# A change to a kernel

A Trainium2 kernel in raw Bass. Each change is traced through the code before it is run; then its result is given, and at the end why.

## The inputs

The reference program's inputs, by name, type and shape:

~~~text
L0_attn_x: float32 [4, 512, 128]
L0_attn_WQ: float32 [128, 128]
L0_attn_WK: float32 [128, 128]
L0_attn_WV: float32 [128, 128]
L0_attn_WO: float32 [128, 128]
L0_ffn_Wr: float32 [128, 8]
L0_ffn_W1: float32 [8, 128, 512]
L0_ffn_b1: float32 [8, 512]
L0_ffn_W2: float32 [8, 512, 128]
L0_ffn_b2: float32 [8, 128]
L1_attn_ln1_g: float32 [128]
L1_attn_ln1_b: float32 [128]
L1_attn_Wq: float32 [128, 1024]
L1_attn_bq: float32 [1024]
L1_attn_Wk: float32 [128, 1024]
L1_attn_bk: float32 [1024]
L1_attn_Wv: float32 [128, 1024]
L1_attn_bv: float32 [1024]
L1_attn_Wg: float32 [128, 1024]
L1_attn_bg: float32 [1024]
L1_attn_decay_logit: float32 [16]
L1_attn_Wo: float32 [1024, 128]
L1_attn_bo: float32 [128]
L1_attn_ln2_g: float32 [128]
L1_attn_ln2_b: float32 [128]
L1_attn_W1: float32 [128, 512]
L1_attn_b1: float32 [512]
L1_attn_W2: float32 [512, 128]
L1_attn_b2: float32 [128]
L1_ffn_w1_w: float32 [512, 128]
L1_ffn_w1_s: float32 [512]
L1_ffn_w2_w: float32 [512, 128]
L1_ffn_w2_s: float32 [512]
L1_ffn_h1_w: float32 [512, 512]
L1_ffn_h1_s: float32 [512]
L1_ffn_h2_w: float32 [512, 512]
L1_ffn_h2_s: float32 [512]
L1_ffn_w3_w: float32 [128, 512]
L1_ffn_w3_s: float32 [128]
~~~

## The kernel

This version passes the check below. Parts that the changes do not touch are left out, as marked.

~~~python
from contextlib import ExitStack
import concourse.bass as bass
from concourse import mybir
ALU = mybir.AluOpType
ACT = mybir.ActivationFunctionType
AXX = mybir.AxisListType.X
F32 = mybir.dt.float32
F32R = mybir.dt.float32r
BF16 = mybir.dt.bfloat16
U32 = mybir.dt.uint32
P = 128
NB = 4
TB = 4
SEQ = TB * P
NT = NB * TB
H = 16
DK = P // H
NG = 4
E = 8
TOPK = 2
CAP = int(NB * SEQ * 1.25 / E)
SLOTS = TOPK * CAP
ST = SLOTS // P
HALF = SLOTS // 2
FF = 4
LF = 8
EPS = 1e-5
DUMP = E * SLOTS
NEG = -1e30
NW = NB * NG
KC = [(0,), (1,), (2, 3)]
NK = len(KC)
NKU = 4 * NK
ROWB = 3
KEYB = 3
# ... lines 36 to 42 stand in the diff
_at = 0
for _name, _n in COLS:
# ... lines 45 to 49 left out
def _ring():
    at = {("q", 0): 0, ("k", 0): 1}
    for G in range(NW):
# ... lines 53 to 58 left out
def _turns():
    at = {}
    for w in range(NW):
        before, g = w // NG - 1, w % NG
# ... lines 63 to 94 left out
def build(nc, d):
    ctx = ExitStack()
    with ctx:
        def sb(name, shape, dt=F32):
            return ctx.enter_context(nc.sbuf_tensor(name, shape, dt))
        def sem(name):
            return ctx.enter_context(nc.semaphore(name))
        def right(name, shape, dt=F32):
            return ctx.enter_context(nc.sbuf_tensor(name, shape, dt, side="right"))
        ps = ctx.enter_context(nc.psum_tensor("ps", [P, 8, 512], F32))
        X = sb("X", [P, NT, P])
        const = sb("const", [P, N_CONST])
        cols = sb("cols", [P, N_COLS])
        rows = sb("rows", [P, len(ROWS), P])
        ident = const[:, 0:P]
        tri_f = const[:, 2 * P:3 * P]
# ... lines 111 to 116 stand in the diff
        onesb = sb("onesb", [P, P], BF16)
        mhalf = sb("mhalf", [P, NT])
# ... lines 119 to 130 left out
        OG = sb("OG", [P, SEQ])
        OT = sb("OT", [P, SEQ])
# ... lines 133 to 135 left out
        rstd = sb("rstd", [P, 4])
        stats1 = sb("stats1", [P, 4, 6])
# ... lines 138 to 151 stand in the diff
        top = sb("top", [P, TB, 8])
        topi = sb("topi", [P, TB, 8], U32)
# ... lines 154 to 160 left out
        sel = sb("sel", [P, 8, 8])
        keep = sb("keep", [P, 2 * NT])
# ... lines 163 to 178 stand in the diff
            wv = early("wv", [P, P])
            mask4 = early("mask4", [P, 4, P], F32R)
            HL = early("HL", [P, 2, 2, SEQ], F32R)
            QS = early("QS", [P, 2, SEQ], F32R)
            QM = early("QM", [P, 2, SEQ], F32R)
            KP = early("KP", [P, 3, TB, 4, P], F32R)
            MX = early("MX", [P, TB, 4, 32], F32R)
            xnT = early("xnT", [P, NB * SEQ])
            V = early("V", [P, TB * H, 32])
            VR = early("VR", [P, NT, P])
        wide = ("Wv", "Wk", "Wg", "Wq")
        narrow = ("W1", "w1_w", "w2_w")
        square = ("h1_w", "h2_w")
        high = {n: right("high_" + n, [P, LF * P], F32R) for n in wide}
        low = {n: right("low_" + n, [P, LF * P], F32R) for n in wide}
        high.update({n: right("high_" + n, [P, FF * P], F32R) for n in narrow})
        low.update({n: right("low_" + n, [P, FF * P], F32R) for n in narrow})
        high.update({n: right("high_" + n, [P, FF, FF * P], F32R) for n in square})
        low.update({n: right("low_" + n, [P, FF, FF * P], F32R) for n in square})
        with ExitStack() as experts:
            def middle(name, shape, dt=F32):
# ... lines 200 to 206 stand in the diff
            HT = middle("HT", [P, 2, FF, SLOTS])
            whole = {n: middle("whole_" + n, [P, LF * P]) for n in wide}
            whole.update({n: middle("whole_" + n, [P, FF * P]) for n in narrow})
            whole.update({n: middle("whole_" + n, [P, FF, FF * P]) for n in square})
        wqp = VR[:, NT - 1, :]
        wkp = VR[:, NT - 2, :]
        first_k = low["Wv"][:, 0:SEQ]
        nm0 = VR[:, NT - 3, 0:NT]
        nmr0 = VR[:, NT - 3, NT:2 * NT]
# ... lines 216 to 223 left out
        vs = sb("vs", [P, 2, SEQ])
        gs = sb("gs", [P, 2, SEQ])
        qp = sb("qp", [P, 2, SEQ])
        G = sb("G", [P, 2, 2 * TB, P])
        ubo = sb("ubo", [P, TB, P])
        u = xnL
        rx = xn2T[:, :].rearrange("p (t n) -> p t n", n=P)
        kv = OG[:, :]
        turned_full = OT[:, :]
# ... lines 233 to 240 stand in the diff
        wqk_in = sem("wqk_in")
        w0_in = sem("w0_in")
# ... lines 243 to 257 left out
        zero_set, mhalf_set, ones_set, kp_set = sem("zero_set"), sem("mhalf_set"), sem("ones_set"), sem("kp_set")
# ... lines 259 to 272 left out
        zeroed, scattered = sem("zeroed"), sem("scattered")
        ew_in = [sem(f"ew_in{s}") for s in range(2)]
        xs_in = [sem(f"xs_in{s}") for s in range(2)]
        xt_full, xt_high, xt_done = sem("xt_full"), sem("xt_high"), sem("xt_done")
        ew_high, ew_low = sem("ew_high"), sem("ew_low")
# ... lines 278 to 285 stand in the diff
        nearly_sent = sem("nearly_sent")
# ... lines 287 to 289 left out
        combined = sem("combined")
# ... lines 291 to 304 left out
        bank = [ps[:, i, :] for i in range(8)]
# ... lines 306 to 310 left out
        def _(sp):
# ... lines 312 to 318 left out
                sp.dma_start(t[:, :], d[n]).then_inc(w0_in, 16)
# ... lines 320 to 326 stand in the diff
                sp.wait_ge(zero_set, 1)
                sp.dma_start(qk_dram[b, 0, :, 24:32, :], zero[:, 0:SEQ]).then_inc(pads_out[b], 16)
                sp.wait_ge(ones_set, 1)
                sp.dma_start(qk_dram[b, 1, :, 24:32, :], ones).then_inc(pads_out[b], 16)
            def store_planes(b):
                sp.wait_ge(parts, 2 * b + 1)
                for c in (0, 2):
                    sp.dma_start(qk_dram[b, 0, :, 8 * c:8 * c + 8, :], HL[:, 0, 0, :].bitcast(F32)).then_inc(q_planes, 16)
                sp.wait_ge(halves, 2 * b + 1)
                sp.dma_start(qk_dram[b, 0, :, 8:16, :], HL[:, 0, 1, :].bitcast(F32)).then_inc(q_planes, 16)
                sp.wait_ge(parts, 2 * b + 2)
                for c in (0, 1):
                    sp.dma_start(qk_dram[b, 1, :, 8 * c:8 * c + 8, :], HL[:, 1, 0, :].bitcast(F32)).then_inc(k_planes, 16)
                sp.wait_ge(halves, 2 * b + 2)
                sp.dma_start(qk_dram[b, 1, :, 16:24, :], HL[:, 1, 1, :].bitcast(F32)).then_inc(k_planes, 16)
            def pad(G):
                b, g = G // NG, G % NG
                if g == 0 or G == 1:
                    sp.wait_ge(pads_out[b], 32)
                    sp.wait_ge(q_planes, 48 * (b + 1))
                if G >= 2:
                    sp.wait_ge(tp_free, TURNS["max", G - 2] + 1)
                sp.dma_start(QS[:, G % 2, :].bitcast(F32),
                             qk_dram[b, 0, 4 * g:4 * g + 4].rearrange("h r n -> (h r) n")).then_inc(qs_in[G % 2], 16)
                if g == 0 or G == 1:
                    sp.wait_ge(k_planes, 48 * (b + 1))
                if G < 3:
                    sp.wait_ge(kp_set, G + 1)
                else:
                    sp.wait_ge(ts_full, NKU * (G - 2))
                for i in range(4):
                    sp.dma_start(KP[32 * i:32 * i + 32, G % 3, :, i, :].bitcast(F32), qk_dram[b, 1, 4 * g + i]).then_inc(kp_in[G % 3], 16)
            store_pads(0)
            store_planes(0)
            pad(1)
            for b in range(1, NB):
# ... lines 363 to 377 stand in the diff
                sp.wait_ge(y_full, x + 1)
                sp.dma_start(W1[:, s, :], d["eW1"][bass.ts(x, P), :]).then_inc(ew_in[s], 16)
                sp.dma_start(W2[:, s, :, :], d["eW2"][bass.ts(x, FF * P), :]
# ... lines 381 to 392 stand in the diff
                else:
                    sp.dma_start(whole[n][:, :], d[n]).then_inc(whole_in[k], 16)
            sp.wait_ge(pv_done, NW * TB)
            load_weights(0, 0)
            load_weights(1, 1)
            for e in range(E):
                sp.dma_start(eb2[:, e, :], d["eb2"][e].partition_broadcast(P)).then_inc(eb2_in, 16)
            sp.wait_ge(scattered, 16 * TOPK * NT)
            load_rows(0, 0)
            load_rows(1, 1)
            for n in wide:
                load_whole(n, 0)
# ... lines 405 to 411 stand in the diff
                    for n in narrow:
                        load_whole(n, 1)
# ... lines 414 to 419 stand in the diff
                             yo[:, :, :]).then_inc(out_done, 16)
            sp.wait_ge(out_done, 16 * NB)
        @block.gpsimd
        def _(g):
# ... lines 424 to 426 left out
            g.memset(zero[:, :], 0.0).then_inc(zero_set, 1)
            g.memset(ones, 1.0).then_inc(ones_set, 1)
            g.wait_ge(mhalf_set, 1)
            def first_rsqrt(i, c):
                g.wait_ge(var0, i + 1)
                g.tensor_tensor(rstd0[:, c], veps0[:, c], mhalf[:, c], ALU.pow).then_inc(rs0, 1)
# ... lines 433 to 437 left out
            g.tensor_tensor(nmr0[:, TB:NT], nm0[:, TB:NT], rstd0[:, TB:NT], ALU.mult).then_inc(rs0, 1)
# ... lines 439 to 449 left out
            def scatter(b, pairs):
# ... lines 451 to 453 left out
                for n in pairs:
                    if b == NB - 1 and n % TB == 0:
                        g.wait_ge(pos_last, n // TB + 1)
# ... lines 457 to 463 stand in the diff
                g.tensor_tensor(rstd[:, c], veps[:, c], mhalf[:, c], ALU.pow).then_inc(rs_last, 1)
# ... lines 465 to 470 left out
            for w in range(NW):
                before, at = w // NG - 1, w % NG
                select(w, 0)
                if at == 0 and before > 0:
                    scatter(before - 1, range(2, 4))
                if at == 1 and before >= 0:
                    rsqrt(varA, rsA, before + 1)
                select(w, 1)
                if at == 0 and before > 0:
                    scatter(before - 1, range(4, 6))
                select(w, 2)
                if at == 0 and before > 0:
# ... lines 483 to 489 stand in the diff
            scatter(NB - 2, range(4, 7))
            last_rsqrt(1)
            scatter(NB - 2, range(7, 8))
# ... lines 493 to 508 stand in the diff
            def add_bo(c):
                g.wait_ge(u_done, c + 1)
                g.tensor_tensor(ubo[:, :, :], u[:, :, :],
                                rows[:, ROW["bo"]:ROW["bo"] + 1, :].to_broadcast([P, TB, P]), ALU.add).then_inc(ubo_done, 1)
            def add_b2(c):
                xc = X[:, c * TB:(c + 1) * TB, :]
                g.wait_ge(u_done, c + 1)
                g.tensor_tensor(xc, xc, rows[:, ROW["b2"]:ROW["b2"] + 1, :].to_broadcast([P, TB, P]),
                                ALU.add).then_inc(xb_done, 1)
            def low_half(n, halves_of):
# ... lines 519 to 541 stand in the diff
                    rsqrt1(c + 1)
                rsqrt(varC, rsC, 2 * c + 1)
# ... lines 544 to 546 left out
                if c + 1 < NB:
                    add_bo(c + 1)
# ... lines 549 to 556 stand in the diff
            act.dma_start(cols[:, :], d["cols"]).then_inc(par_in, 16)
            act.wait_ge(par_in, 32)
            act.activation(identr[:, :], ident, ACT.Copy).then_inc(bfc, 1)
            act.activation(mask4[:, :, :], const[:, P:2 * P].rearrange("p (a n) -> p a n", a=1).to_broadcast([P, 4, P]),
# ... lines 561 to 564 left out
            def keep_x(b):
                act.wait_ge(tp0, b + 1)
                act.activation(xnT[:, b * SEQ:(b + 1) * SEQ], bank[4 + b % 2], ACT.Copy).then_inc(tc0, 1)
# ... lines 568 to 592 left out
            def split_v(b):
                act.wait_ge(pv_done, NG * TB * b)
# ... lines 595 to 662 left out
            act.wait_ge(pv_done, TB * (NW - 1) + 2)
            act.wait_ge(tp_full, TURNS["out", NW - 2] + 1)
# ... lines 665 to 669 left out
            act.wait_ge(pv_done, TB * NW)
# ... lines 671 to 680 left out
            def split_square(n, h):
                act.wait_ge(whole_in[2], 16 * len(square))
# ... lines 683 to 686 left out
            def round_rows(x):
                act.wait_ge(xt_full, x + 3)
                act.activation(XST[:, x % 2, 0, 0:512], bank[6], ACT.Copy)
                act.activation(XST[:, x % 2, 0, 512:SLOTS], bank[7][:, 0:P], ACT.Copy).then_inc(xt_high, 1)
            round_weights(0)
            round_rows(0)
            for x in range(E):
                s = x % 2
                for f in range(FF):
                    act.wait_ge(h_full, x * FF + f + 1)
                    at = COL["eb1"] + x * FF + f
                    act.activation(HT[:, s, f, :].rearrange("p (a n) -> p a n", a=2),
                                   ps[:, 2 * (f % 2):2 * (f % 2) + 2, 0:HALF], ACT.Gelu,
                                   bias=cols[:, at:at + 1]).then_inc(h_done, 1)
# ... lines 701 to 823 left out
        def _(v):
            v.sem_inc(xt_done, 1)
            v.sem_inc(h_done, 2)
            v.sem_inc(y_done, 1)
            v.sem_inc(y_full, 2)
# ... lines 829 to 836 left out
            def ln_stats(src, link, var_s):
# ... lines 838 to 845 left out
                v.tensor_scalar(veps[:, :], mv[:, :, 1], EPS, None, ALU.add).then_inc(var_s, 1)
# ... lines 847 to 859 left out
            def first_stats(ts):
# ... lines 861 to 873 left out
                v.tensor_scalar(veps0[:, c], mv0[:, c, 1], EPS, None, ALU.add).then_inc(var0, 1)
# ... lines 875 to 882 left out
            v.tensor_scalar(planes(wkp)[:, :, 2:3, :], of_heads(wk, 1), -1.0, None, ALU.mult).then_inc(wp_set, 1)
            v.tensor_copy(planes(wqp)[:, :, 0:3:2, :], of_heads(wq, 2))
            v.tensor_scalar(planes(wqp)[:, :, 1:2, :], of_heads(wq, 1), -1.0, None, ALU.mult).then_inc(wp_set, 1)
# ... lines 886 to 890 left out
            def add_low(n, dst, src, sign, done):
                v.wait_ge(par_in, 32)
                v.wait_ge(first_high, n)
                v.scalar_tensor_tensor(out=dst, in0=src, scalar=sign, in1=dst.bitcast(F32), op0=ALU.mult,
                                       op1=ALU.add).then_inc(done, 1)
# ... lines 896 to 927 left out
            def add_max(G):
                v.wait_ge(tp_full, TURNS["max", G] + 1)
                v.tensor_tensor(QM[:, G % 2, :], QS[:, G % 2, :].bitcast(F32), tp_bank, ALU.add).then_inc(tp_free, 1)
            def normalise(G):
# ... lines 932 to 936 left out
                v.tensor_tensor(
                    O[:, :, g * 32:(g + 1) * 32].rearrange("p t (i k) -> p t i k", k=DK), o[:, :, :, 0:DK],
                    rden[:, :].rearrange("p (t i a) -> p t i a", t=TB, a=1).to_broadcast([P, TB, 4, DK]),
                    ALU.mult).then_inc(tp_free, 1)
            def tail_of(b):
                link = Order(lT, NLT, b)
                def xt(t):
                    return X[:, bass.ds(b * TB + t, 1), :].rearrange("p a n -> p (a n)")
                def add():
                    v.wait_ge(tp_full, TURNS["wo", b] + 1)
                    xb = X[:, b * TB:(b + 1) * TB, :]
                    v.tensor_tensor(xb, tiles(tp_bank), xb, ALU.add).then_inc(tp_free, 1)
                def stats_():
                    v.wait_ge(tp_free, TURNS["wo", b] + 1)
# ... lines 951 to 956 stand in the diff
                    v.tensor_copy(lg[:, :, :], tp_bank[:, 0:TB * E].rearrange("p (t e) -> p t e", e=E)).then_inc(tp_free, 1)
# ... lines 958 to 975 left out
                def ranks():
                    v.wait_ge(tp_full, TURNS["ranks", b] + 1)
                    v.scalar_tensor_tensor(out=sel[:, :, :], in0=tp_bank[:, 0:64].rearrange("p (n e) -> p n e", e=8),
                                           scalar=float(CAP), in1=oh[:, :, :], op0=ALU.is_le, op1=ALU.mult)
                    v.tensor_tensor(rank[:, :, :].rearrange("p (t k) e -> p t (k e)", k=2),
                                    tp_bank[:, 0:64].rearrange("p (t n) -> p t n", n=16),
                                    slot_base.rearrange("p (a n) -> p a n", a=1).to_broadcast([P, TB, 16]),
                                    ALU.add).then_inc(tp_free, 1)
                def place():
                    kb = keep[:, 2 * TB * b:2 * TB * (b + 1)]
                    v.wait_ge(tp_free, TURNS["ranks", b] + 1)
                    v.tensor_reduce(kb, sel[:, :, :], AXX, ALU.add)
# ... lines 988 to 994 stand in the diff
                def count():
                    link(v.tensor_reduce(here[:, :], oh[:, :, :].rearrange("p (t k) e -> p (k e) t", k=2), AXX, ALU.add))
                    link(v.tensor_tensor(seen[:, :], seen[:, :], here[:, :], ALU.add))
                    v.tensor_copy(seenb[:, :], seen[:, :])
                    assert link.k == NLT, link.k
                return add, stats_, norm, take_logits, choose, spread, ranks, place, count
# ... lines 1001 to 1004 left out
            for w in range(NW):
                b, g = w // NG, w % NG
                rows_next = w + 1 < NW
                if b and g == 0:
                    add, stats_, norm, take_logits, choose, spread, ranks, place, count = tail_of(b - 1)
# ... lines 1010 to 1045 left out
            def last_tail(h):
                b = NB - 1
                ts = (2 * h, 2 * h + 1)
                t2, n4 = slice(2 * h, 2 * h + 2), slice(4 * h, 4 * h + 4)
# ... lines 1050 to 1064 left out
                def add():
                    v.wait_ge(last_full[h], 3)
                    xb = X[:, b * TB + 2 * h:b * TB + 2 * h + 2, :]
                    v.tensor_tensor(xb, tiles(bank[h][:, 0:2 * P]), xb, ALU.add).then_inc(last_free[h], 1)
                    v.wait_ge(last_free[h], 3)
                    v.sem_inc(v_paced, 1)
                    for t in ts:
# ... lines 1072 to 1074 left out
                    for t in ts:
                        ins = v.bn_aggr(mv[:, t, :], stats[:, t, :])
# ... lines 1077 to 1082 stand in the diff
                                              ALU.subtract, ALU.mult)
                    ins.then_inc(xn_last, 1)
                def choose():
                    v.wait_ge(last_full[h], 5)
                    v.tensor_copy(lg[:, t2, :], bank[h][:, 0:2 * E].rearrange("p (t e) -> p t e", e=E)).then_inc(last_free[h], 1)
                    v.wait_ge(last_free[h], 5)
                    v.sem_inc(v_paced, 1)
                    for t in ts:
# ... lines 1091 to 1096 left out
                    v.tensor_tensor(dl[:, TB * b + 2 * h:TB * b + 2 * h + 2], top[:, t2, 1], top[:, t2, 0], ALU.subtract).then_inc(dl_last, 1)
# ... lines 1098 to 1102 left out
                    v.tensor_copy(ohb[:, n4, :], oh[:, n4, :]).then_inc(oh_last, 1)
                def place():
# ... lines 1105 to 1107 left out
                    v.tensor_tensor(rank[:, n4, :].rearrange("p (t k) e -> p t (k e)", k=2),
                                    bank[h][:, 0:32].rearrange("p (t n) -> p t n", n=16),
                                    slot_base.rearrange("p (a n) -> p a n", a=1).to_broadcast([P, 2, 16]),
                                    ALU.add).then_inc(last_free[h], 1)
                    v.wait_ge(last_free[h], 6)
                    at = 2 * TB * b + 4 * h
                    kb = keep[:, at:at + 4]
                    v.tensor_reduce(kb, sel[:, n4, :], AXX, ALU.add)
                    step(v.tensor_tensor(rank[:, n4, :], rank[:, n4, :], oh[:, n4, :], ALU.mult))
                    step(v.tensor_reduce(pos[:, n4], rank[:, n4, :], AXX, ALU.add))
                    db = dump_row[:, at:at + 4]
# ... lines 1119 to 1125 stand in the diff
            heads1, add1, norm1, choose1, place1 = last_tail(1)
            heads0()
# ... lines 1128 to 1141 left out
            kb = keep[:, :].rearrange("p (t k) -> p t k", k=2)
            v.tensor_tensor(wb[:, :, 0], w1t[:, :], kb[:, :, 0], ALU.mult)
            gates(v.tensor_tensor(w1t[:, :], w1t[:, :], ex[:, :], ALU.mult))
            gates(v.tensor_tensor(wb[:, :, 1], w1t[:, :], kb[:, :, 1], ALU.mult))
            v.wait_ge(w1_in, 16 * 6)
            v.wait_ge(eb2_in, 16 * E)
            def store_rows(x, s):
                v.wait_ge(xt_high, x + 1)
                v.tensor_tensor(XST[:, s, 1, 0:512], bank[6], XST[:, s, 0, 0:512].bitcast(F32), ALU.subtract)
                v.tensor_tensor(XST[:, s, 1, 512:SLOTS], bank[7][:, 0:P], XST[:, s, 0, 512:SLOTS].bitcast(F32),
                                ALU.subtract).then_inc(xt_done, 1)
# ... lines 1153 to 1162 stand in the diff
                v.wait_ge(w_high, k)
                v.tensor_tensor(low[n][:, :], whole[n][:, :], high[n][:, :].bitcast(F32), ALU.subtract).then_inc(w_low, 1)
            def split_square(n, h, k):
                v.wait_ge(w_high, k)
                part = slice(2 * h, 2 * h + 2)
                v.tensor_tensor(low[n][:, part, :], whole[n][:, part, :], high[n][:, part, :].bitcast(F32),
# ... lines 1169 to 1179 stand in the diff
                if x == 3:
                    for i, n in enumerate(narrow):
                        split_flat(n, len(wide) + 1 + i)
                if x >= 4:
                    split_square(square[(x - 4) // 2], x % 2, len(wide) + len(narrow) + x - 3)
            link = Order(lC, 0, 0)
            def tile_x(c, t):
# ... lines 1187 to 1197 stand in the diff
                                                     in1=tile_x(c, t), op0=ALU.mult, op1=ALU.add)
                    if h and k:
                        ins.then_inc(combined, 1)
                        v.wait_ge(combined, c + 1)
                    else:
                        link(ins)
            def both_variances(c):
                v.tensor_scalar(veps1[:, 0, c], mv1[:, c, 1], EPS, None, ALU.add)
                return v.tensor_scalar(veps1[:, 1, c], mv1[:, c, 1], 1.0 + EPS, EPS * EPS, ALU.mult, ALU.add)
# ... lines 1207 to 1229 left out
            def attend_state(c, f):
# ... lines 1231 to 1233 left out
                v.scalar_tensor_tensor(out=kv, in0=bank[1], scalar=cols[:, COL["bk"] + f:COL["bk"] + f + 1],
                                       in1=vs[:, s, :], op0=ALU.add, op1=ALU.mult).then_inc(k_done, 1)
# ... lines 1236 to 1238 left out
                v.tensor_tensor_scan(st, decay[:, f:f + 1].to_broadcast([P, SEQ]), kv, 0.0,
                                     ALU.mult, ALU.add).then_inc(st_done, 1)
            def attend_out(c, f):
# ... lines 1242 to 1244 left out
                v.scalar_tensor_tensor(out=qp[:, s, :], in0=gs[:, s, :], scalar=1.0, in1=qp[:, s, :],
                                       op0=ALU.add, op1=ALU.mult).then_inc(qg_done, 1)
                v.wait_ge(st_done, n + 1)
                v.wait_ge(qg_done, n + 1)
                v.scalar_tensor_tensor(out=oT[:, f, :], in0=qp[:, s, :], scalar=0.0625, in1=st,
                                       op0=ALU.mult, op1=ALU.mult).then_inc(o_ready, 1)
# ... lines 1251 to 1253 left out
            def residual(c):
# ... lines 1255 to 1257 left out
                v.tensor_tensor(ubo[:, :, :], tiles(bank[5]), ubo[:, :, :], ALU.add).then_inc(row_done, 1)
# ... lines 1259 to 1261 left out
                v.tensor_tensor(rx, ubo[:, :, :], X[:, c * TB:(c + 1) * TB, :], ALU.add).then_inc(rx_done, 1)
            def residual_apply(c):
                ln_apply(lambda t: ubo[:, t, :], lambda t: xn[:, t, :], rsC, 2 * c + 1, xnC)
            def second(c):
# ... lines 1266 to 1268 left out
                v.tensor_tensor(X[:, c * TB:(c + 1) * TB, :], tiles(bank[5]), rx, ALU.add).then_inc(row_done, 1)
# ... lines 1270 to 1273 left out
            def gated(b, f):
# ... lines 1275 to 1277 left out
                v.scalar_tensor_tensor(out=hF[:, f, :], in0=bank[(7, 1, 3, 7)[f]],
                                       scalar=cols[:, COL["w2_s"] + f:COL["w2_s"] + f + 1],
                                       in1=hF[:, f, :], op0=ALU.mult, op1=ALU.mult).then_inc(a_done, 1)
# ... lines 1281 to 1296 left out
            def result(c):
# ... lines 1298 to 1301 left out
                v.tensor_tensor(yo, tiles(bank[5]), rows[:, ROW["w3_s"]:ROW["w3_s"] + 1, :].to_broadcast([P, TB, P]),
                                ALU.mult).then_inc(row_done, 1)
                v.wait_ge(row_done, row + 1)
                v.tensor_tensor(yo, yo, X[:, c * TB:(c + 1) * TB, :], ALU.add).then_inc(y_out, 1)
# ... lines 1306 to 1375 left out
        def _(pe):
            pe.wait_ge(zero_set, 1)
# ... lines 1378 to 1405 left out
            def row_scores(G, u):
                to = one_bank(u, G)
# ... lines 1408 to 1420 left out
            def key_scores(w, n):
# ... lines 1422 to 1426 left out
                for j in KC[c]:
                    at = OFF[j] - OFF[KC[c][0]]
# ... lines 1429 to 1496 left out
            pe.matmul(bank[3], wkp, xnT[:, 0:SEQ], start=True, stop=True).then_inc(first_full, 1)
            pe.wait_ge(wp_set, 2)
            pe.matmul(bank[7], wqp, xnT[:, 0:SEQ], start=True, stop=True).then_inc(first_full, 1)
# ... lines 1500 to 1649 left out
            pe.wait_ge(tp_free, len(TURNS))
            def turn_rows(x, s, n):
# ... lines 1652 to 1658 stand in the diff
                pe.wait_ge(ew_low, x + 1)
                for f in range(FF):
                    pe.wait_ge(h_done, x * FF + f + 1)
                    cs = slice(f * P, (f + 1) * P)
                    for a in range(2):
                        to, c = ps[:, 2 * (f % 2) + a, 0:HALF], slice(a * HALF, (a + 1) * HALF)
                        pe.matmul(to, W1H[:, 0, cs], XST[:, s, 0, c], start=True, stop=False)
                        pe.matmul(to, W1H[:, 1, cs], XST[:, s, 0, c], start=False, stop=False)
                        mm = pe.matmul(to, W1H[:, 0, cs], XST[:, s, 1, c], start=False, stop=True)
                    mm.then_inc(h_full, 1)
                if following:
                    turn_rows(x + 1, 1 - s, n + s)
                pe.wait_ge(ew_in[s], n * 32)
                pe.wait_ge(h_done, x * FF + FF + 2)
                pe.wait_ge(y_done, x + 1)
                for j in range(ST):
# ... lines 1675 to 1681 stand in the diff
                    pe.matmul(tiles(bank[0]), identr[:, :], spare, start=True, stop=True)
            pe.wait_ge(nearly_sent, 1)
            stay_awake(20)
            turn_rows(0, 0, 1)
            for x in range(E):
# ... lines 1687 to 1693 stand in the diff
                pe.wait_ge(t_done, n)
                for t in range(TB):
                    mm = pe.transpose(bank[4][:, t * P:(t + 1) * P], src[:, t, :], ident)
# ... lines 1697 to 1699 left out
            def turn_residual(c):
                turn("x2", c, xn, xnC, 2 * c + 1)
# ... lines 1702 to 1788 left out
            def hidden(what, b, f, name, src, high_ready, low_ready):
# ... lines 1790 to 1792 left out
                to = bank[6 + n % 2]
                for c in range(FF):
                    pe.wait_ge(high_ready, b * FF + c + 1)
                    pe.matmul(to, high[name][:, c, cs], src[:, c, 0, :], start=(c == 0), stop=False)
                    pe.matmul(to, low[name][:, c, cs], src[:, c, 0, :], start=False, stop=False)
                for c in range(FF):
                    pe.wait_ge(low_ready, b * FF + c + 1)
                    mm = pe.matmul(to, high[name][:, c, cs], src[:, c, 1, :], start=False, stop=(c == FF - 1))
                mm.then_inc(hid_full, 1)
            def first_hidden(b, f):
                if f == 0:
                    pe.wait_ge(a_done, b * FF + FF)
# ... lines 1805 to 1811 stand in the diff
                mm = pe.transpose(bank[6][:, t * P:(t + 1) * P], xp[:, t, :], ident)
            mm.then_inc(t_half, 1)
            pe.wait_ge(xp_done, 1)
            for t in (2, 3):
                mm = pe.transpose(bank[4][:, (t - 2) * P:(t - 1) * P], xp[:, t, :], ident)
# ... lines 1817 to 1866 left out
def shape_constants():
# ... lines 1868 to 1874 left out
    at = 3 * P
    for k in range(TOPK):
        for e in range(E):
            c[:, at + k * E + e] = e * SLOTS + k * CAP - 1
    at += 16
    for t in range(NT):
        for k in range(TOPK):
            c[:, at + 2 * t + k] = DUMP + k * NT * P + t * P + i
# ... lines 1883 to 1888 stand in the diff
    c[:, at + 2] = plane == 3
    return c
def kernel(**inputs):
    import numpy as np
    import concourse.bacc as _bacc
    from concourse.bass_utils import run_bass_kernel_spmd as _run
    a = {k: np.asarray(v) for k, v in inputs.items()}
# ... lines 1896 to 1919 left out
~~~

## The check

Each version is built for the chip and then run in the instruction-level simulator with its race detector on. The run must end, and the outputs must be finite and agree with the reference within bounds. A version can fail by a data race, a semaphore race, a deadlock, NaN or inf, wrong values, a read of memory that it has not written, or a refusal by the build. The simulator fills memory that was never written with NaN and refuses most reads of bytes that still belong to an earlier tile.

## Change 1, to the kernel above

~~~diff
--- before.py
+++ after.py
@@ -36,7 +36,9 @@
 UNITS = [(1, 0), (1, 1), (2, 0), (2, 1), (0, 0), (2, 2), (3, 0), (3, 1), (3, 2), (3, 3)]
 PTW = 10 * P
 OFF = [sum(SEQ - i * P for i in range(j)) for j in range(TB + 1)]
-N_CONST = 3 * P + 16 + 2 * NT + 8 + 3
+N_CONST = 3 * P + 16 + 2 * NT + 8 + E * ST + ST + 3
+ROWN = P + 1
+SPILL = TOPK * NB * SEQ
 COLS = [("ln1_g", 1), ("ln1_b", 1), ("ln2_g", 1), ("ln2_b", 1), ("bq", LF), ("bk", LF), ("bv", LF), ("bg", LF),
         ("decay_logit", LF), ("b1", FF), ("w1_s", FF), ("w2_s", FF), ("h1_s", FF), ("h2_s", FF), ("eb1", E * FF)]
 COL = {}
@@ -111,6 +113,8 @@
         slot_base = const[:, 3 * P:3 * P + 16]
         dump_row = const[:, 3 * P + 16:3 * P + 16 + 2 * NT]
         iota8 = const[:, 3 * P + 16 + 2 * NT:3 * P + 24 + 2 * NT]
+        spill_row = const[:, N_CONST - 3 - ST - E * ST:N_CONST - 3 - ST]
+        plane_row = const[:, N_CONST - 3 - ST:N_CONST - 3]
         low_q, low_k, pad_k = (const[:, N_CONST - 3 + i:N_CONST - 2 + i] for i in range(3))
         identr = sb("identr", [P, P], F32R)
         trib = sb("trib", [P, P], BF16)
@@ -138,14 +142,12 @@
         mv1 = sb("mv1", [P, 4, 2])
         veps1 = sb("veps1", [P, 2, 4])
         rstd1 = sb("rstd1", [P, 2, 4])
-        xn = sb("xn", [P, TB, P])
-        stats0 = sb("stats0", [P, NT, 6])
-        mv0 = sb("mv0", [P, NT, 2])
-        veps0 = sb("veps0", [P, NT])
-        rstd0 = sb("rstd0", [P, NT])
-        xnL = sb("xnL", [P, TB, P])
+        xn_rows = sb("xn_rows", [P, TB, ROWN])
+        xn = xn_rows[:, :, 0:P]
+        xnL_rows = sb("xnL_rows", [P, TB, ROWN])
+        xnL = xnL_rows[:, :, 0:P]
         def normed(b):
-            return xnL if b == NB - 1 else xn
+            return xnL_rows if b == NB - 1 else xn_rows
         wr = sb("wr", [P, E])
         xn2T = sb("xn2T", [P, SEQ])
         lg = sb("lg", [P, TB, E])
@@ -163,16 +165,21 @@
         pos = sb("pos", [P, 8])
         pos2 = sb("pos2", [P, 8])
         posS = sb("posS", [P, 2, 8], U32)
-        posG = sb("posG", [P, 2 * NT], U32)
+        spill = sb("spill", [P, 2, ST])
+        rowS = sb("rowS", [P, 2, ST], U32)
         dl = sb("dl", [P, NT])
         ex = sb("ex", [P, NT])
         w1t = sb("w1t", [P, NT])
         wts = sb("wts", [P, 2 * NT])
-        zero = sb("zero", [P, 10 * P])
-        YS = zero[:, :].rearrange("p (s j n) -> p s j n", s=2, n=P)
+        zero = sb("zero", [P, 10 * ROWN])
+        YS = zero[:, 0:10 * P].rearrange("p (s j n) -> p s j n", s=2, n=P)
         with ExitStack() as attention:
             def early(name, shape, dt=F32):
                 return attention.enter_context(nc.sbuf_tensor(name, shape, dt))
+            stats0 = early("stats0", [P, NT, 6])
+            mv0 = early("mv0", [P, NT, 2])
+            veps0 = early("veps0", [P, NT])
+            rstd0 = early("rstd0", [P, NT])
             PT = early("PT", [P, 4, PTW])
             wq = early("wq", [P, P])
             wk = early("wk", [P, P])
@@ -200,7 +207,7 @@
                 return experts.enter_context(nc.sbuf_tensor(name, shape, dt))
             W1 = middle("W1", [P, 2, FF * P])
             W2 = middle("W2", [P, 2, FF, P])
-            XS = middle("XS", [P, 2, ST, P])
+            XS = middle("XS", [P, 2, ST, ROWN])
             XST = middle("XST", [P, 2, 2, SLOTS], F32R)
             W1H = middle("W1H", [P, 2, FF * P], F32R)
             eb2 = middle("eb2", [P, E, P])
@@ -233,8 +240,8 @@
         xp = O[:, :, :]
         yo = zero[:, 0:SEQ].rearrange("p (t n) -> p t n", n=P)
         st = zero[:, SEQ:2 * SEQ]
-        xs_dram = nc.dram_tensor("xs_dram", [DUMP + TOPK * NB * SEQ, P], F32, kind="Internal").ap()
-        ys_dram = nc.dram_tensor("ys_dram", [DUMP, P], F32, kind="Internal").ap()
+        xs_dram = nc.dram_tensor("xs_dram", [DUMP + TOPK * NB * SEQ, ROWN], F32, kind="Internal").ap()
+        ytok_dram = nc.dram_tensor("ytok_dram", [SPILL + DUMP, P], F32, kind="Internal").ap()
         qk_dram = nc.dram_tensor("qk_dram", [NB, 2, H, 32, SEQ], F32, kind="Internal").ap()
         x_in = [sem(f"x_in{b}") for b in range(NB)]
         par_in = sem("par_in")
@@ -278,8 +285,9 @@
         h_full, h_done = sem("h_full"), sem("h_done")
         y_full, y_done = sem("y_full"), sem("y_done")
         ys_out = [sem(f"ys_out{s}") for s in range(2)]
+        rows_set = sem("rows_set")
         rows_in = [sem(f"rows_in{t}") for t in range(TB)]
-        batch_in = [sem(f"batch_in{c}") for c in range(NB)]
+        batch_in = [None] + [sem(f"batch_in{c}") for c in range(1, NB)]
         eb2_in = sem("eb2_in")
         whole_in = [sem(f"whole_in{k}") for k in range(3)]
         w_high, w_low = sem("w_high"), sem("w_low")
@@ -320,7 +328,11 @@
             zv = xs_dram[0:DUMP, :].rearrange("(p r) n -> p (r n)", p=P)
             def clear_slots(i):
                 sp.wait_ge(zero_set, 1)
-                sp.dma_start(zv[:, i * 10 * P:(i + 1) * 10 * P], zero[:, :]).then_inc(zeroed, 16)
+                sp.dma_start(zv[:, i * 10 * ROWN:(i + 1) * 10 * ROWN], zero[:, :]).then_inc(zeroed, 16)
+            tv = ytok_dram[0:SPILL, :].rearrange("(p r) n -> p (r n)", p=P)
+            def clear_tokens(i):
+                sp.wait_ge(zero_set, 1)
+                sp.dma_start(tv[:, i * 8 * P:(i + 1) * 8 * P], zero[:, 0:8 * P]).then_inc(zeroed, 16)
             def load_rows_of(t, n):
                 sp.dma_start(t[:, :, :], d[n].rearrange("(f p) n -> p f n", p=P)).then_inc(w1_in, 16)
             def store_pads(b):
@@ -363,15 +375,16 @@
                 store_pads(b)
             for i, n in enumerate(("bo", "b2", "w3_s")):
                 sp.dma_start(rows[:, i, :], d[n].partition_broadcast(P)).then_inc(w1_in, 16)
-            for G in range(2, NW):
-                if G % NG == 3 and G // NG + 1 < NB:
-                    store_planes(G // NG + 1)
-                pad(G)
-                if G in (2, 3, 4, 5):
-                    clear_slots(G - 2)
-                elif G == 10:
+            for w in range(2, NW):
+                if w % NG == 3 and w // NG + 1 < NB:
+                    store_planes(w // NG + 1)
+                pad(w)
+                if w in (2, 3, 4, 5):
+                    clear_slots(w - 2)
+                    clear_tokens(w - 2)
+                elif w == 10:
                     load_rows_of(lwo, "Wo")
-                elif G == 12:
+                elif w == 12:
                     load_rows_of(lw2, "W2")
                     load_rows_of(fw3, "w3_w")
             def load_weights(x, s):
@@ -381,12 +394,23 @@
                              .rearrange("(f p) n -> p f n", p=P)).then_inc(ew_in[s], 16)
             def load_rows(x, s):
                 sp.wait_ge(xt_full, x + 1)
+                if x >= 2:
+                    sp.wait_ge(rows_set, 3 * (x - 1))
                 sp.dma_start(XS[:, s, :, :], xs_dram[bass.ts(x, SLOTS), :]
                              .rearrange("(j p) n -> p j n", p=P)).then_inc(xs_in[s], 16)
-            def send(x, s):
-                sp.wait_ge(y_done, x + 2)
-                sp.dma_start(ys_dram[bass.ts(x, SLOTS), :].rearrange("(j p) n -> p j n", p=P),
-                             YS[:, s, :, :]).then_inc(ys_out[s], 16)
+            of_tokens = ytok_dram[0:SPILL, :].rearrange("(k b t p) n -> b t p k n", k=2, b=NB, t=TB)
+            of_batch = ytok_dram[0:SPILL, :].rearrange("(k b t p) n -> b k p t n", k=2, b=NB, t=TB)
+            def load_first():
+                sp.wait_ge(ys_out[0], 16 * ST * E // 2)
+                sp.wait_ge(ys_out[1], 16 * ST * E // 2)
+                for t in range(TB):
+                    sp.dma_start(G[:, 0, 2 * t:2 * t + 2, :], of_tokens[0, t]).then_inc(rows_in[t], 16)
+            def load_batch(b):
+                if b >= 2:
+                    sp.wait_ge(combined, b - 1)
+                for k in range(2):
+                    sp.dma_start(G[:, b % 2, :, :].rearrange("p (t k) n -> p t k n", k=2)[:, :, k, :],
+                                 of_batch[b, k]).then_inc(batch_in[b], 16)
             def load_whole(n, k):
                 if n in square:
                     sp.dma_start(whole[n][:, :, :], d[n].rearrange("(f p) n -> p f n", p=P)).then_inc(whole_in[k], 16)
@@ -405,7 +429,6 @@
             for x in range(E):
                 if x + 2 < E:
                     load_rows(x + 2, x % 2)
-                send(x, x % 2)
                 if x + 2 < E:
                     load_weights(x + 2, x % 2)
                 if x == 0:
@@ -414,6 +437,9 @@
                 if x == 1:
                     for n in square:
                         load_whole(n, 2)
+            load_first()
+            for b in range(1, NB):
+                load_batch(b)
             for b in range(NB):
                 sp.wait_ge(y_out, b + 1)
                 sp.dma_start(d["out"][b * SEQ:(b + 1) * SEQ, :].rearrange("(t p) n -> p t n", p=P),
@@ -457,7 +483,7 @@
                         g.sem_inc(g_paced, 1)
                     g.indirect_dma_start(
                         out=xs_dram, out_offset=bass.IndirectOffsetOnAxis(ap=posS[:, b % 2, n:n + 1], axis=0),
-                        in_=normed(b)[:, n // 2, :], in_offset=None).then_inc(scattered, 16)
+                        in_=normed(b)[:, n // 2, 0:ROWN], in_offset=None).then_inc(scattered, 16)
             def last_rsqrt(h):
                 c = slice(2 * h, 2 * h + 2)
                 g.wait_ge(var_last, h + 1)
@@ -483,7 +509,7 @@
                     scatter(before - 1, range(6, 8))
                 if at == 3 and before >= 0 and w + 1 < NW:
                     if before == 0:
-                        g.wait_ge(zeroed, 64)
+                        g.wait_ge(zeroed, 128)
                     scatter(before, range(0, 2))
             scatter(NB - 2, range(0, 4))
             last_rsqrt(0)
@@ -493,16 +519,18 @@
             scatter(NB - 1, range(0, 6))
             g.sem_inc(nearly_sent, 1)
             scatter(NB - 1, range(6, 8))
-            g.wait_ge(ys_out[0], 16 * E // 2)
-            g.wait_ge(ys_out[1], 16 * E // 2)
-            def gather(b, which=range(2 * TB)):
-                if b >= 2:
-                    g.wait_ge(combined, b - 1)
-                for i in which:
-                    c = b * 2 * TB + i
+            def send(x, s):
+                g.wait_ge(rows_set, 3 * x + 3)
+                if x < E - 1:
+                    g.wait_ge(y_done, x + 2)
+                for j in range(ST):
+                    if x == E - 1:
+                        g.wait_ge(y_done, E + j + 1)
                     g.indirect_dma_start(
-                        out=G[:, b % 2, i, :], out_offset=None, in_=ys_dram,
-                        in_offset=bass.IndirectOffsetOnAxis(ap=posG[:, c:c + 1], axis=0)).then_inc(batch_in[b], 16)
+                        out=ytok_dram, out_offset=bass.IndirectOffsetOnAxis(ap=rowS[:, s, j:j + 1], axis=0),
+                        in_=YS[:, s, j, :], in_offset=None).then_inc(ys_out[s], 16)
+            for x in range(E):
+                send(x, x % 2)
             def rsqrt1(n):
                 g.wait_ge(var1, n)
                 g.tensor_tensor(rstd1[:, :, :], veps1[:, :, :], mhalf2, ALU.pow).then_inc(rs1, 1)
@@ -519,23 +547,15 @@
                 g.wait_ge(t_done, n + 1)
                 g.tensor_tensor(halves_of[:, 1, :], turned_full, halves_of[:, 0, :].bitcast(F32),
                                 ALU.subtract).then_inc(t_low, 1)
-            for t in range(TB):
-                for i in (2 * t, 2 * t + 1):
-                    g.indirect_dma_start(
-                        out=G[:, 0, i, :], out_offset=None, in_=ys_dram,
-                        in_offset=bass.IndirectOffsetOnAxis(ap=posG[:, i:i + 1], axis=0)).then_inc(rows_in[t], 16)
             for h in range(2):
                 c = slice(2 * h, 2 * h + 2)
                 g.wait_ge(var_half, h + 1)
                 g.tensor_tensor(rstd1[:, 1, c], veps1[:, 1, c], mhalf[:, c], ALU.pow).then_inc(rs_half, 1)
             g.tensor_tensor(rstd1[:, 0, :], veps1[:, 0, :], mhalf[:, 0:4], ALU.pow).then_inc(rs_half, 1)
             low_half(TURNED["a", 0], aT)
-            gather(1)
             add_bo(0)
             add_b2(0)
-            gather(2, range(0, 4))
             rsqrt1(1)
-            gather(2, range(4, 8))
             low_half(TURNED["a", 1], aT)
             for c in range(NB):
                 if c and c + 1 < NB:
@@ -549,8 +569,6 @@
                     add_b2(c + 1)
                 rsqrt(varC, rsC, 2 * c + 2)
                 low_half(TURNED["x3", c], aT2)
-                if c == 0:
-                    gather(3)
         @block.scalar
         def _(act):
             act.dma_start(const[:, :], d["const"]).then_inc(par_in, 16)
@@ -951,6 +969,7 @@
                     ln_stats(xt, link, varA)
                 def norm():
                     v.wait_ge(scattered, b * 16 * TOPK * TB)
+                    v.tensor_copy(xn_rows[:, :, P], dump_row[:, bass.ts(b, 2 * TB)].rearrange("p (t k) -> p t k", k=2)[:, :, 0])
                     ln_apply(xt, lambda t: xn[:, t, :], rsA, b + 1, xnA)
                 def take_logits():
                     v.wait_ge(tp_full, TURNS["logits", b] + 1)
@@ -988,7 +1007,6 @@
                     link(v.tensor_tensor(rank[:, :, :], rank[:, :, :], oh[:, :, :], ALU.mult))
                     link(v.tensor_reduce(pos[:, :], rank[:, :, :], AXX, ALU.add))
                     db = dump_row[:, bass.ts(b, 2 * TB)]
-                    v.tensor_tensor(posG[:, bass.ts(b, 2 * TB)], pos[:, :], kb, ALU.mult)
                     link(v.tensor_tensor(pos2[:, :], pos[:, :], db, ALU.subtract))
                     link(v.tensor_tensor(pos2[:, :], pos2[:, :], kb, ALU.mult))
                     v.tensor_tensor(posS[:, b % 2, :], pos2[:, :], db, ALU.add).then_inc(pos_done, 1)
@@ -1077,6 +1095,8 @@
                     step(ins)
                     v.tensor_scalar(veps[:, t2], mv[:, t2, 1], EPS, None, ALU.add).then_inc(var_last, 1)
                 def norm():
+                    at = 2 * TB * b + 4 * h
+                    v.tensor_copy(xnL_rows[:, t2, P], dump_row[:, at:at + 4].rearrange("p (t k) -> p t k", k=2)[:, :, 0])
                     v.wait_ge(rs_last, h + 1)
                     for t in ts:
                         ins = v.tensor_scalar(xnL[:, t, :], X[:, b * TB + t, :], mv[:, t, 0:1], rstd[:, t:t + 1],
@@ -1119,7 +1139,6 @@
                     step(v.tensor_tensor(pos2[:, n4], pos[:, n4], db, ALU.subtract))
                     step(v.tensor_tensor(pos2[:, n4], pos2[:, n4], kb, ALU.mult))
                     v.tensor_tensor(posS[:, b % 2, n4], pos2[:, n4], db, ALU.add).then_inc(pos_last, 1)
-                    v.tensor_tensor(posG[:, at:at + 4], pos[:, n4], kb, ALU.mult)
                 return heads, add, norm, choose, place
             last_tail.done = 0
             heads0, add0, norm0, choose0, place0 = last_tail(0)
@@ -1153,10 +1172,26 @@
             def low_weights(x, s):
                 v.wait_ge(ew_high, x + 1)
                 v.tensor_tensor(W1H[:, 1, :], W1[:, s, :], W1H[:, 0, :].bitcast(F32), ALU.subtract).then_inc(ew_low, 1)
+            def set_rows(x, s, n):
+                v.wait_ge(xs_in[s], (n + 1) * 16)
+                if n:
+                    v.wait_ge(ys_out[s], n * 16 * ST)
+                v.scalar_tensor_tensor(out=spill[:, s, :], in0=XS[:, s, :, P], scalar=0.0, in1=spill_row[:, bass.ts(x, ST)],
+                                       op0=ALU.is_equal, op1=ALU.mult).then_inc(rows_set, 1)
+                v.wait_ge(rows_set, 3 * x + 1)
+                v.tensor_tensor(spill[:, s, :], spill[:, s, :], XS[:, s, :, P], ALU.add).then_inc(rows_set, 1)
+                v.wait_ge(rows_set, 3 * x + 2)
+                v.tensor_tensor(rowS[:, s, :], spill[:, s, :], plane_row, ALU.add).then_inc(rows_set, 1)
+            def add_eb2_tiles(x, s, n):
+                v.wait_ge(ys_out[s], n * 16 * ST)
+                for j in range(ST):
+                    v.wait_ge(y_full, E + 1 + j + 1)
+                    v.tensor_tensor(YS[:, s, j, :], bank[4 + j // 4][:, (j % 4) * P:(j % 4 + 1) * P], eb2[:, x, :],
+                                    ALU.add).then_inc(y_done, 1)
             def add_eb2(x, s, n):
                 v.wait_ge(y_full, x + 3)
                 if n:
-                    v.wait_ge(ys_out[s], n * 16)
+                    v.wait_ge(ys_out[s], n * 16 * ST)
                 v.tensor_tensor(YS[:, s, 0:4, :], tiles(bank[4]), eb2[:, x:x + 1, :].to_broadcast([P, 4, P]), ALU.add)
                 v.tensor_tensor(YS[:, s, 4:5, :], tiles(bank[5][:, 0:P]), eb2[:, x:x + 1, :], ALU.add).then_inc(y_done, 1)
             def split_flat(n, k):
@@ -1169,11 +1204,17 @@
                                 ALU.subtract).then_inc(w_low, 1)
             low_weights(0, 0)
             store_rows(0, 0)
+            set_rows(0, 0, 0)
+            v.wait_ge(zeroed, 128)
             for x in range(E):
                 if x + 1 < E:
                     low_weights(x + 1, 1 - x % 2)
                     store_rows(x + 1, 1 - x % 2)
-                add_eb2(x, x % 2, x // 2)
+                if x + 1 < E:
+                    set_rows(x + 1, 1 - x % 2, (x + 1) // 2)
+                    add_eb2(x, x % 2, x // 2)
+                else:
+                    add_eb2_tiles(x, x % 2, x // 2)
                 if x in (1, 2):
                     for i, n in enumerate(wide[2 * x - 2:2 * x]):
                         split_flat(n, 2 * x - 1 + i)
@@ -1187,11 +1228,11 @@
                 return X[:, c * TB + t, :]
             def combine(c, h):
                 if c:
-                    v.wait_ge(batch_in[c], 16 * 2 * TB)
+                    v.wait_ge(batch_in[c], 32)
                 for k in range(2):
                     for t in (2 * h, 2 * h + 1):
                         if not c:
-                            v.wait_ge(rows_in[t], 32)
+                            v.wait_ge(rows_in[t], 16)
                         i = 2 * t + k
                         at = c * 2 * TB + i
                         ins = v.scalar_tensor_tensor(out=tile_x(c, t), in0=G[:, c % 2, i, :], scalar=wts[:, at:at + 1],
@@ -1652,7 +1693,7 @@
                 pe.wait_ge(xs_in[s], n * 16)
                 pe.wait_ge(xt_done, x + 1)
                 for j in range(ST):
-                    mm = pe.transpose(bank[6 + j // 4][:, (j % 4) * P:(j % 4 + 1) * P], XS[:, s, j, :], ident)
+                    mm = pe.transpose(bank[6 + j // 4][:, (j % 4) * P:(j % 4 + 1) * P], XS[:, s, j, 0:P], ident)
                 mm.then_inc(xt_full, 1)
             def expert(x, s, n, following):
                 pe.wait_ge(xt_done, x + 2)
@@ -1675,7 +1716,10 @@
                     for f in range(FF):
                         mm = pe.matmul(bank[4 + j // 4][:, (j % 4) * P:(j % 4 + 1) * P], HT[:, s, f, j * P:(j + 1) * P],
                                        W2[:, s, f, :], start=(f == 0), stop=(f == FF - 1))
-                mm.then_inc(y_full, 1)
+                    if not following:
+                        mm.then_inc(y_full, 1)
+                if following:
+                    mm.then_inc(y_full, 1)
             spare = identr[:, :].rearrange("p (a n) -> p a n", a=1).to_broadcast([P, 4, P])
             def stay_awake(n):
                 for _ in range(n):
@@ -1687,7 +1731,7 @@
                 expert(x, x % 2, x // 2 + 1, x + 1 < E)
             pe.wait_ge(w1_in, 16 * 6)
             pe.wait_ge(w_low, len(wide) + len(narrow) + 2 * len(square))
-            pe.wait_ge(y_done, E + 1)
+            pe.wait_ge(y_done, E + ST)
             def turn(what, c, src, ready_sem, value):
                 n = TURNED[what, c]
                 pe.wait_ge(ready_sem, value)
@@ -1805,7 +1849,7 @@
                 hidden("h1", b, f, "h1_w", hA, a_high, a_low)
             def second_hidden(b, f):
                 hidden("h2", b, f, "h2_w", hB, b_high, b_low)
-            pe.wait_ge(rows_in[2], 32)
+            pe.wait_ge(rows_in[0], 16)
             stay_awake(15)
             pe.wait_ge(xp_half, 1)
             for t in (0, 1):
@@ -1883,6 +1927,13 @@
     at += 2 * NT
     c[:, at:at + 8] = np.arange(8)
     at += 8
+    slot = np.arange(ST)[None, :] * P + i[:, None]
+    plane_at = (slot >= CAP) * NT * P - DUMP
+    for e in range(E):
+        c[:, at:at + ST] = SPILL + e * SLOTS + slot - plane_at
+        at += ST
+    c[:, at:at + ST] = plane_at
+    at += ST
     plane = i % 32 // 8
     c[:, at] = np.where(plane == 1, -1.0, 0.0)
     c[:, at + 1] = np.where(plane == 2, -1.0, 0.0)
~~~

### Trace

**1. The diff in order.**
- Constants: N_CONST grows by E*ST + ST; ROWN = 129 and SPILL = 4096 are new. `spill_row` and `plane_row` are new const views.
- `xn` and `xnL` become views of 129-wide tensors, and `normed` returns the wide tensors.
- `posG` is replaced by `spill` and `rowS`. `zero` becomes 1290 wide. `stats0`, `mv0`, `veps0` and `rstd0` move into `early`. XS rows become 129 wide.
- DRAM: `xs_dram` rows are 129 wide; `ys_dram` becomes `ytok_dram`.
- Semaphores: `rows_set` is added and `batch_in[0]` dropped.
- SP: `clear_tokens`, `load_first` and `load_batch` are added, `send` goes, the loop variable G becomes w, and `load_rows` gains a wait.
- GpSimd: 129-wide scatter, `zeroed` 128, `send` by scatter, gathers removed.
- Vector: tag copies, `set_rows`, `add_eb2_tiles`, new counts in `combine`.
- PE: transpose of 0:P, per-tile `y_full` for the last expert, final `y_done` E + ST, `rows_in[0]`.
- Host constants.

**2. Constant columns.** CAP = 320, SLOTS = 640, ST = 5, DUMP = 5120. N_CONST = 384+16+32+8+40+5+3 = 488. `spill_row` is 440:480, `plane_row` 480:485, the last three 485:488. The host cursor reaches 384+16+32+8 = 440 and writes 8 groups of 5, then 5. They match.

**3. Row arithmetic.** The tag is `dump_row` with k = 0, that is 5120 + token. A filled slot gives 5120 + token + plane_at, with plane_at = -5120 or 2048-5120, so token or 2048+token. An empty slot has tag 0: spill_row + plane_at = 4096 + e*640 + slot, at most 9215 in a tensor of 9216 rows. All values are far below 2^24, so fp32 is exact. A dropped pair leaves a cleared row in `ytok_dram`, and `wts` carries the keep factor.

**4. Clears.** 5120/128 = 40 rows of 129 make 5160 = 4*1290. Tokens: 32 rows of 128 make 4096 = 4*1024. Eight DMAs at 16 give 128, which `g.wait_ge(zeroed, 128)` takes before the first scatter; later `ytok_dram` scatters follow on that queue. YS shares bytes with `zero`: `v.wait_ge(zeroed, 128)` precedes the first `add_eb2`.

**5. Who writes column P of the rows?** `v.tensor_copy(xn_rows[:, :, P], ...)` stands after `v.wait_ge(scattered, b * 16 * TOPK * TB)`, so earlier scatters have read the old tags. Vector's queue is strict FIFO, and `pos_done` comes from a later Vector instruction. For the last batch the copy stands before `pos_last`, and no earlier batch uses `xnL_rows`. The scatter's own wait lines are partly left out. XS column P then comes from cleared or scattered rows.

**6. `set_rows` and XS reuse.** Does `load_rows` overwrite tags still being read? x = 2 waits `rows_set` 3, x = 3 waits 6, x = 7 waits 18; `set_rows(x-2)` ends at 3(x-1), namely 3, 6, 18. Closed. `set_rows(2,0,1)` waits `xs_in[0]` 32 and `ys_out[0]` 80; `send(0)` needs `rows_set` 3 and `y_done` 2, and `add_eb2(0)` already gave the second (1 at start, then 2). `set_rows(7,1,3)` waits 240 = three sends of five; `send(5)` needs `y_done` 7, given by `add_eb2(5)` one trip before. No cycle. The three steps wait on 3x+1 and 3x+2 between dependent Vector instructions.

**7. Last `send` and counts.** After x = 0..6 `y_done` is 1+7 = 8; tiles make it 9..13. GpSimd waits E+j+1 = 9..13, and PE's final wait is 13. `y_full` is 2+7 = 9 after x = 6; tile waits E+1+j+1 are 10..14, PE's five increments. `load_weights(7)` wants 8. Counts agree.

**8. Is tile-wise evacuation safe in PSUM?** For x = 7, `following` is false. PE runs

`mm = pe.matmul(bank[4 + j // 4][:, (j % 4) * P:...` for f = 0..3, then `if not following: mm.then_inc(y_full, 1)`,

and goes to j+1 with no wait inside the j loop. The waits (`ew_in`, `h_done`, `y_done, x + 1`) all stand before it. With j = 0 finished, `y_full` is 10. Vector passes `v.wait_ge(y_full, E + 1 + j + 1)` and reads `bank[4 + j // 4]` = bank 4, columns 0:128, all 128 partitions. PE meanwhile writes bank 4, columns 128:256, for j = 1. The same repeats for j = 1 against j = 2 and j = 2 against j = 3; only j = 4 moves to bank 5.

The columns differ, but the Trainium skill's PSUM page states that a TensorE write and a VectorE read in the same bank and quadrant at once raise PSUM_COLLISION even at disjoint columns, and calls for semaphores by bank and quadrant. Does anything hold PE back? `y_done` 9 to 12 is waited on only by GpSimd; PE next asks for 13, after all five tiles. Nothing orders the read of tile 0 against the writes of tiles 1 to 3.

Before the change, one `y_full` followed all five tiles, and the next expert's writes waited on `y_done`. Elsewhere the halves go to separate banks: `xp` tiles 0,1 to bank[6] and 2,3 to bank[4]; `last_tail` uses `bank[h]`. This is a finding.

**9. G and its loads.** G shares the closed `experts` space with XS and XST. `load_first` waits `ys_out` 320 on each semaphore, 16*5*4, all sends; those follow the last tile's `y_done`, hence PE's last reads. Layouts: `of_tokens[0, t]` is [p, k, n] into G at 2t+k; `of_batch[b, k]` is [p, t, n]. `rows_in[t]` gets 16, `batch_in[c]` gets 32, as waited. `load_batch(2)` waits `combined` 1 and `load_batch(3)` waits 2, each freeing its slot. SP reaches the output loop after combine(1), which needs only `batch_in[1]` among the printed waits.

**10. Names and space.** The w renaming keeps SP's closure G the tensor; `pad(G)` has its own parameter. Small tensors grow by some 200 bytes while 640 bytes move to `early`; the total cannot be formed. The moved statistics are used in the first normalisation, and expert loads come after `pv_done, NW * TB`. Other uses of `xn` are in lines left out.

**11. Weighing.** Index arithmetic, semaphore counts and DRAM ordering close. The remaining fault is step 8: in the last expert, Vector reads bank 4 while PE, unordered, writes the same bank. Four matmuls per tile follow at once, so the accesses are expected to overlap. Values would probably be right in a simulator that kept columns apart, so the outcome rests on bank-level detection; the check's race class is taken to include bank conflicts. The forecast is a race on bank 4.

Verdict before the run: it fails with a data race (chance of passing: 36 in 100).

### Result

The version failed with a data race.

~~~text
PsumBankConflict: PSUM bank conflict (core 0): DVE READ(ps) and the earlier PE WRITE(ps) both use PSUM bank 4, partitions 0-31, and nothing orders them: the earlier instruction is PE instruction #1438 and engine DVE is only synchronized with PE instructions through #1428.
Prior Instruction I-6198 :  PE Matmult out=[dt.float32@ps_set+2432:[[4096, 128], [1, 128]]] in=[dt.float32@W2_set+640:[[1024, 128], [1, 128]], dt.float32@HT_set+3584:[[5120, 128], [1, 128]]] start_tensor_calc=False stop_tensor_calc=False tile_size=(128, 128) tile_position=(0, 0) 
Current Instruction I-3158 : DVE TensorTensor wait:S[y_full]>=10 out=[dt.float32@zero_set+640:[[1290, 128], [1, 128]]] in=[dt.float32@ps_set+2048:[[4096, 128], [1, 128]], dt.float32@eb2_set+896:[[1024, 128], [1, 128]]] op=AluOpType.add  update:S[y_done]++1
~~~

## Trying a fix

Step 8 found this fault. The DVE TensorTensor released by `y_full` 10 reads tile 0 in PSUM bank 4; PE Matmult #1438 writes that bank unordered, DVE being synchronized only through #1428. The repair gives each last-expert tile its own bank, keeping tile-wise sending.

~~~diff
--- before.py
+++ after.py
@@ -1187,5 +1187,5 @@
                 for j in range(ST):
                     v.wait_ge(y_full, E + 1 + j + 1)
-                    v.tensor_tensor(YS[:, s, j, :], bank[4 + j // 4][:, (j % 4) * P:(j % 4 + 1) * P], eb2[:, x, :],
+                    v.tensor_tensor(YS[:, s, j, :], bank[(4 + j) % 8][:, 0:P], eb2[:, x, :],
                                     ALU.add).then_inc(y_done, 1)
             def add_eb2(x, s, n):
@@ -1715,5 +1715,6 @@
                 for j in range(ST):
                     for f in range(FF):
-                        mm = pe.matmul(bank[4 + j // 4][:, (j % 4) * P:(j % 4 + 1) * P], HT[:, s, f, j * P:(j + 1) * P],
+                        to = bank[4 + j // 4][:, (j % 4) * P:(j % 4 + 1) * P] if following else bank[(4 + j) % 8][:, 0:P]
+                        mm = pe.matmul(to, HT[:, s, f, j * P:(j + 1) * P],
                                        W2[:, s, f, :], start=(f == 0), stop=(f == FF - 1))
                     if not following:
~~~

Tiles 0 to 4 use banks 4, 5, 6, 7 and 0, so no bank is written while Vector reads it. Banks 6 and 7 are free after `xt_done` 9, bank 0 after the last `h_done`, and PE waits for `y_done` 13 before reusing any. No count or space changes. The remaining risk is a later fault, such as the new loads into `G`, that this one hid. Chance of passing: 80 in 100.

The patched version failed with a data race.

~~~text
RaceCondition: Single-core race (core 0)
WRITE(G) without proper synchronization with prior op READ(whole_h2_w) which is DVE instruction #571, but this WRITE is only synchronized with DVE instructions through #570. The current op is SDMA packets on HWDGE queue of SP (qSPDynamicHW) engines 0,1,2,3,4,5,6,7,8,9,10,11,12,13,14,15 (#175 on engine 0).
Prior Instruction I-3168 : DVE TensorTensor wait:S[w_high]>=11 out=[dt.float32r@low_h2_w_set+1024:[[2048, 128], [1, 1024]]] in=[dt.float32@whole_h2_w_set+1024:[[2048, 128], [1, 1024]], dt.float32@high_h2_w_set+1024:[[2048, 128], [1, 1024]]] op=AluOpType.subtract  update:S[w_low]++1
[cut]
~~~

### A second try, on top of the first

The bank conflict is gone and a fault that it hid now shows. An SP queue DMA writing `G` is ordered after DVE only through #570, while DVE #571 reads `whole_h2_w`, whose bytes `G` overlaps. That read is `split_square` in trip x = 7, which follows `add_eb2_tiles` and raises `w_low`. `load_first` and `load_batch(1)` wait only for `ys_out`, hence for tile sends released by `y_done` up to 13, before the split. The printed old gathers had the same bound for batch 0 but issued `gather(1)` after `low_half`, so the second half of `G` is likely the part hit; the cut message does not say. A repair must order SP after the last split: `w_low` reaches 4 + 3 + 4 = 11. Waiting once in `load_first` covers every load.

~~~diff
--- before.py
+++ after.py
@@ -402,4 +402,5 @@
             of_batch = ytok_dram[0:SPILL, :].rearrange("(k b t p) n -> b k p t n", k=2, b=NB, t=TB)
             def load_first():
+                sp.wait_ge(w_low, len(wide) + len(narrow) + 2 * len(square))
                 sp.wait_ge(ys_out[0], 16 * ST * E // 2)
                 sp.wait_ge(ys_out[1], 16 * ST * E // 2)
~~~

`w_low` 11 is raised by #571 itself, the last reader of the `whole` tensors, and Vector waits for `w_high` before it, so Scalar's reads are covered too. The split needs nothing that SP issues afterwards, so no cycle arises, and PE already waits for the same count. The risk left is a further overlap or ordering fault around the early `G` loads of later batches. Chance of passing: 82 in 100.

The patched version passed the check.

The run confirms that separate banks and the `w_low` wait together pass the check; the patched version was not run on a chip. Both faults are cured, but waiting in `load_first` likely holds back more than needed: the kernel above gathered batch 0 without that order and passed. A wait before `load_batch(1)` may be enough, but the printed lines do not show which half of `G` overlaps `whole_h2_w`. The cover claimed for Scalar's reads rests on left-out lines.

## Why change 1 failed

The deciding rule is the Trainium skill's PSUM page: two engines that access one bank and 32-partition quadrant at the same time collide even at disjoint columns. Before the change, one `y_full` after all five tiles kept Vector's read behind PE's last write.

The second fault has its own rule: a DMA into reused SBUF bytes needs order after their earlier accesses, here the last reader. `ys_out` proves that the tiles were sent, not that Vector finished the split behind them. The old `gather(1)` stood after `low_half`; the change moved batch 1's load ahead of that.

A run on hardware would be at risk: the PSUM page reports PSUM_COLLISION and wrong data where such accesses overlap in time. It was not run there.

The trace in hindsight. Step 8 decided it, and the first message confirms the bank, the wait value and the missing order; its pair is tile 0 against tile 3, within step 8's "tiles 1 to 3". The result also settles step 11's doubt about bank-level detection, but its "The remaining fault is step 8" was too narrow: a second race stood behind the first. Step 9 is where it was missed. It tied G only to "XS and XST" and did not ask about the `whole_` tensors, which the last `split_square` reads after `add_eb2_tiles`; some allocations before `vs` are left out. Its `ys_out` argument covers PE's last reads, not that split. Steps 5 and 10 also rested partly on left-out lines.

To carry over. When a change splits one completion signal into one per tile, check that the reader of a signalled tile does not share a PSUM bank and quadrant with the tiles TensorE writes next, unless a wait orders those writes after the read; disjoint columns do not help. When it moves a load earlier, check that it is still ordered after the last read and the last write of every tensor whose bytes the load reuses.
